# A change to a kernel

A Trainium2 kernel in Tile. Each change is traced through the code before it is run; then its result is given, and at the end why.

## The inputs

The reference program's inputs, by name, type and shape:

~~~text
x: float32 [2708, 256]
adj: int32 [2708, 2708]
L0_gnn_W: float32 [256, 256]
L0_gnn_a: float32 [512]
L0_ffn_Wg: float32 [256, 8]
L0_ffn_bg: float32 [8]
L0_ffn_W1: float32 [8, 256, 1024]
L0_ffn_b1: float32 [8, 1024]
L0_ffn_W2: float32 [8, 1024, 256]
L0_ffn_b2: float32 [8, 256]
L1_gnn_W_gcn: float32 [255, 255]
L1_gnn_W_att: float32 [256, 256]
L1_gnn_a_att: float32 [512, 1]
L1_ffn_gate_w: float32 [256, 16]
L1_ffn_gate_b: float32 [16]
L1_ffn_w1: float32 [16, 256, 512]
L1_ffn_b1: float32 [16, 512]
L1_ffn_w2: float32 [16, 512, 256]
L1_ffn_b2: float32 [16, 256]
L1_ffn_gamma: float32 [256]
L1_ffn_beta: float32 [256]
~~~

## The kernel

This version passes the check below. Parts that the changes do not touch are left out, as marked.

~~~python
import math
from contextlib import ExitStack
import concourse.bass as bass
import concourse.tile as tile
from concourse import mybir
from concourse.masks import make_identity
from concourse._compat import with_exitstack
F32 = mybir.dt.float32
F32R = mybir.dt.float32r
F8 = mybir.dt.float8e4
BF16 = mybir.dt.bfloat16
ET = mybir.EngineType
LANDED = mybir.DependencyInfo(mybir.DependencyClass.Sync, mybir.DependencyReason.DATA)
I32 = mybir.dt.int32
AF = mybir.ActivationFunctionType
OP = mybir.AluOpType
AX = mybir.AxisListType
PSUM = bass.MemoryType.PSUM
DRAM = bass.MemoryType.DRAM
P = 128
LN_EPS = 1e-5
TINY = 2.0 ** -100
MIN_NORM = 1e-15
THETA_EPS = 2.0 ** -23
LEAST = math.acosh(1.0 + THETA_EPS)
LN_TABLE = "natural_log_exp_and_others"
TANH_TABLE = "exp_and_others"
class Turns:
    def __init__(self):
        self.now, self.due = 0, []
    def start(self, piece, after=0):
        self.due.append([self.now + after, piece])
    def step(self):
        for entry in list(self.due):
            if entry[0] <= self.now:
                wait = next(entry[1], None)
                if wait is None:
                    self.due.remove(entry)
                else:
                    entry[0] = self.now + wait
        self.now += 1
    def finish(self):
        while self.due:
            self.now = max(self.now, min(entry[0] for entry in self.due))
            self.step()
@with_exitstack
def kernel_body(
    ctx: ExitStack,
# ... lines 49 to 65 left out
    L1_ffn_b1: bass.AP,
    L1_ffn_w2: bass.AP,
    L1_ffn_b2: bass.AP,
    L1_ffn_gamma: bass.AP,
    L1_ffn_beta: bass.AP,
    out: bass.AP,
):
    nc = tc.nc
    ctx.enter_context(tc.manual_schedule(engines={ET.PE, ET.Activation, ET.DVE, ET.SP}))
    N, D = x.shape
    DC = D // P
    T = -(-N // P)
    TF = N // P
    TAIL = N - TF * P
    assert D == 256 and 0 < TAIL < P and T == TF + 1
# ... lines 81 to 87 stand in the diff
    row = ctx.enter_context(tc.tile_pool(name="row", bufs=2))
    sm = ctx.enter_context(tc.tile_pool(name="scalars", bufs=1))
    dram = ctx.enter_context(tc.tile_pool(name="dram", bufs=1, space=DRAM))
    stage = {}
    def psum_stage(**tags):
        if "scope" in stage:
            stage["scope"].close()
        stage["scope"] = ExitStack()
        stage["n"] = stage.get("n", 0) + 1
        stage["pool"] = stage["scope"].enter_context(
            tc.tile_pool(name=f"psum{stage['n']}", bufs=1, space=PSUM))
        stage["tags"] = tags
    ctx.callback(lambda: stage["scope"].close())
    def ps_tile(name, tag="wide", dtype=F32):
        return stage["pool"].tile([P, 2048 // mybir.dt.size(dtype)], dtype, name=name, tag=tag,
                                  bufs=stage["tags"][tag])
    def row_tile(name, bufs):
        return row.tile([P, D], F32, name=name, tag=name, bufs=bufs)
# ... lines 106 to 112 left out
    def rows_in_chunks(name, src, pool=const, queue=nc.gpsimd):
        tl = pool.tile([P, DC, src.shape[1]], F32, name=name)
        queue.dma_start(tl, src.rearrange("(c p) f -> p c f", p=P))
        return tl
    mask_scope = ctx.enter_context(ExitStack())
    mask_t = mask_scope.enter_context(tc.tile_pool(name="mask", bufs=1)).tile(
        [P, T, W], F8, name="mask_t")
    room_scope = ExitStack()
    rooms = [room_scope.enter_context(tc.tile_pool(name=f"room{k}", bufs=1)).tile(
        [P, 4096], F32, name=f"room{k}") for k in range(2)]
    a0_scope = ExitStack()
    a0_pool = a0_scope.enter_context(tc.tile_pool(name="a0", bufs=1))
    def adj_rows(i):
        return rooms[i % 2][:, :N].bitcast(I32)
    def mask_rows(i):
        return rooms[i % 2][:, N:N + N // 2].bitcast(BF16)
    def load_adj(i, r):
        nc.sync.dma_start(adj_rows(i)[:r], adj[i * P:i * P + r, :])
    x_all = a0_pool.tile([P, T, D], F32, name="x_all")
    LAG = 4
    def load_x(t0, t1):
        nc.sync.dma_start(
            x_all[:, t0:t1, :], x[t0 * P:t1 * P, :].rearrange("(t p) d -> p t d", p=P)
        )
# ... lines 137 to 149 stand in the diff
    load_adj(*tiles[0])
    load_adj(*tiles[1])
    ident = const.tile([P, P], F32, name="ident")
    make_identity(nc, ident)
    def filled(name, value, cols=1, dtype=F32, pool=const):
        tl = pool.tile([P, cols], dtype, name=name)
        nc.gpsimd.memset(tl, value)
        return tl
    def counted(name, pattern, base, step, cols, dtype=F32):
        tl = const.tile([P, cols], dtype, name=name)
        nc.gpsimd.iota(tl, pattern=pattern, base=base, channel_multiplier=step,
                       allow_small_or_imprecise_dtypes=True)
        return tl
    eps, x_total = filled("eps", LN_EPS), filled("x_total", 0.0, D, pool=a0_pool)
    nc.scalar.preload_act_table_set(LN_TABLE)
    w0_t = a0_pool.tile([P, DC, D + 3], F32, name="w0_t")
    for c in range(DC):
        ps = ps_tile("w0_ps")
        for o in range(DC):
            nc.tensor.transpose(
                ps[:, o * P:(o + 1) * P], w0_rows[o][:, c * P:(c + 1) * P], ident
            )
        nc.scalar.copy(w0_t[:, c, :D], ps[:, :D])
    def score_weights():
# ... lines 174 to 180 left out
        for k, (which, coef) in enumerate(((1, 0.2), (1, 0.8), (0, 0.8))):
            nc.scalar.activation(w0_t[:, :, D + k], raw[:, :, which], AF.Copy, scale=coef)
    count = [0]
    def stat(n, dtype=F32):
        count[0] += 1
        small = n <= 24
        return sm.tile([P, 24 if small else 48], dtype, name=f"stat{count[0]}",
                       tag="stat" if small else "stat_w", bufs=44 if small else 8)[:, :n]
    def kept(name, fill=None, cols=T):
        tl = sm.tile([P, cols], F32, name=name)
        if fill is not None:
            nc.gpsimd.memset(tl, fill)
        return tl
    def ts(a, s1, op0, s2=None, op1=None, dtype=F32):
        o = stat(a.shape[1], dtype)
        if op1 is None:
            nc.vector.tensor_scalar(o, a, s1, None, op0=op0)
        else:
            nc.vector.tensor_scalar(o, a, s1, s2, op0=op0, op1=op1)
        return o
    def tt(a, b, op, o=None):
        o = stat(a.shape[1]) if o is None else o
        nc.vector.tensor_tensor(o, a, b, op)
        return o
    def sts(a, s, op0, b, op1, o=None):
        o = stat(a.shape[1]) if o is None else o
        nc.vector.scalar_tensor_tensor(o, a, s, b, op0=op0, op1=op1)
        return o
    def recip(a):
        o = stat(a.shape[1])
        nc.vector.reciprocal(o, a)
        return o
# ... lines 213 to 224 stand in the diff
        down = ts(k, -1.0, OP.mult, 254.0, OP.add, dtype=I32)
        scale = ts(down, 23, OP.logical_shift_left, dtype=I32).bitcast(F32)
        m = tt(tt(u, scale, OP.mult), ts(scale, -1.0, OP.add), OP.add)
        z = tt(m, recip(ts(m, 2.0, OP.add)), OP.mult)
        z2 = tt(z, z, OP.mult)
        terms = [2.0 / (2 * n + 1) for n in range(8)]
        q = ts(z2, terms[7], OP.mult)
        for c in reversed(terms[1:7]):
            q = sts(q, c, OP.add, z2, OP.mult)
        q = sts(q, terms[0], OP.add, z, OP.mult)
        return tt(ts(k, -127.0, OP.add, math.log(2.0), OP.mult), q, OP.add)
    class Norm:
        def __init__(self, name):
            self.mv = kept(f"mv_{name}", 1.0, cols=2 * T).rearrange("p (t k) -> p t k", k=2)
            self.rstd = kept(f"rstd_{name}")
        def stats(self, src, t, r):
            st = row.tile([P, 6], F32, name="bn")
            nc.vector.bn_stats(st[:r], src)
            nc.vector.bn_aggr(self.mv[:r, t, :], st[:r])
        def root(self, group):
            lo, n = group[0][0], len(group)
            o = self.rstd[:, lo:lo + n]
            nc.scalar.activation(o, self.mv[:, lo:lo + n, 1], AF.Ln, bias=eps)
            nc.scalar.activation(o, o, AF.Exp, scale=-0.5)
        def mend(self, group):
            lo, n = group[0][0], len(group)
            o = self.rstd[:, lo:lo + n]
            newton(self.mv[:, lo:lo + n, 1], o, LN_EPS, o)
        def apply(self, dst, src, t, r):
            nc.vector.tensor_scalar(dst, src, self.mv[:r, t, 0:1], self.rstd[:r, t:t + 1],
                                    op0=OP.subtract, op1=OP.mult)
        def shift(self, group):
            lo, n = group[0][0], len(group)
            return sts(self.mv[:, lo:lo + n, 0], -1.0, OP.mult, self.rstd[:, lo:lo + n], OP.mult)
        def apply_s(self, dst, src, t, r, shift):
            nc.scalar.activation(dst, src, AF.Identity, scale=self.rstd[:r, t:t + 1], bias=shift[:r])
    ln_a0 = Norm("a0")
    def turn_rows(src, r, ps=None):
        if ps is None:
            ps = ps_tile("tr_ps")[:, :D].rearrange("p (c n) -> p c n", n=P)
        for c in range(DC):
            nc.tensor.transpose(ps[:, c, :r], src[:, c * P:(c + 1) * P], ident[:r, :r])
# ... lines 267 to 271 left out
    nc.gpsimd.iota(nobody[:, D:D + 1].bitcast(I32), pattern=[[0, 1]], base=N, channel_multiplier=1)
    minus_one, half, ones_f = filled("minus_one", -1.0), filled("half", 0.5), filled("ones_f", 1.0, 32)
    ident_bf = const.tile([P, P], BF16, name="ident_bf")
    nc.gpsimd.tensor_copy(ident_bf, ident)
    nc.gpsimd.memset(mask_t[:, TF, :], 1.0)
    nc.gpsimd.memset(mask_t[:, :TF, N:], 0.0)
    wg0 = rows_in_chunks("wg0", L0_ffn_Wg)
    wg1 = rows_in_chunks("wg1", L1_ffn_gate_w)
    E0, E1 = L0_ffn_Wg.shape[1], L1_ffn_gate_w.shape[1]
    bg0 = broadcast_rows("bg0", L0_ffn_bg, 0, E0)
    bg1 = broadcast_rows("bg1", L1_ffn_gate_b, 0, E1)
    w1x = const.tile([P, DC, 2 * D], F32, name="w1x")
    rank = {E: counted(f"rank{E}", [[-1, E]], E, 0, E) for E in (E0, E1)}
    tri = filled("tri", 1.0, P, BF16)
    nc.gpsimd.affine_select(out=tri, in_=tri, pattern=[[1, P]], compare_op=OP.is_gt,
                            fill=0.0, base=0, channel_multiplier=-1)
    ones_bf = filled("ones_bf", 1.0, P, BF16)
    valid = filled("valid", 1.0, T)
    nc.gpsimd.affine_select(out=valid, in_=valid, pattern=[[-P, T]], compare_op=OP.is_gt,
                            fill=0.0, base=N, channel_multiplier=-1)
# ... lines 292 to 298 left out
    def sums_d(name, zero=False):
        t = dram.tile([N + P, D], F32, name=name)
        if zero:
            nc.sync.dma_start(t[:TF * P, :].rearrange("(t p) d -> p t d", p=P),
                              nobody[:, :D].unsqueeze(1).to_broadcast([P, TF, D]))
            nc.sync.dma_start(t[TF * P:N, :], nobody[:TAIL, :D])
        nc.sync.dma_start(t[N:, :], nobody[:, :D])
        return t
    class Router:
        def __init__(self, layer, E, groups, w_gate, b_gate):
            self.w_gate, self.b_gate, self.E, self.layer = w_gate, b_gate, E, layer
            self.blocks = NB = blocks_of(E)
            self.rows_d = dram.tile([NB * P, RW], F32, name=f"rows_d{layer}")
            self.logits = sm.tile([P, T, E], F32, name=f"logits{layer}")
            nc.gpsimd.memset(self.logits, 0.0)
            self.hot = sm.tile([P, T, 2, E], BF16, name=f"hot{layer}")
            self.place = sm.tile([P, T, 2], I32, name=f"place{layer}")
            self.tail = sm.tile([P, T, 3], F32, name=f"tail{layer}")
            nc.gpsimd.iota(self.tail.bitcast(I32)[:, :, 0], pattern=[[P, T]], base=0,
                           channel_multiplier=1)
            self.room, self.page, self.next = (
                kept(f"{name}{layer}", 0.0, E) for name in ("room", "page", "next"))
# ... lines 321 to 323 left out
        def fill(self, lo=0, hi=None):
            hi = self.blocks if hi is None else min(hi, self.blocks)
            nc.sync.dma_start(self.rows_d[lo * P:hi * P, :].rearrange("(b p) d -> p b d", p=P),
                              nobody.unsqueeze(1).to_broadcast([P, hi - lo, RW]))
        def turn(self, two):
            ps = ps_tile("tr_ps").rearrange("p (t c n) -> p t c n", c=DC, n=P)
            for q, (t, r) in enumerate(two):
                turn_rows(self.rows[t][:r, :D], r, ps[:, q])
            self.xt[two[0][0]] = ps
        def evict(self, two):
            ps = self.xt.pop(two[0][0])
            xt = row.tile([P, 2, DC, P], F32, name="xts", bufs=2)
            if two[1][1] == P:
                nc.scalar.copy(xt, ps)
            else:
                for q, (t, r) in enumerate(two):
                    nc.scalar.copy(xt[:, q, :, :r], ps[:, q, :, :r])
            for q, (t, r) in enumerate(two):
                self.xt[t] = xt[:, q]
        def gate(self, two):
            ps = ps_tile("gate_ps")[:, :2 * self.E].rearrange("p (t e) -> p t e", e=self.E)
            for q, (t, r) in enumerate(two):
                project(ps[:r, q], self.xt.pop(t), self.w_gate, r)
            self.ps[two[0][0]] = ps
        def take(self, two):
            ps = self.ps.pop(two[0][0])
            for q, (t, r) in enumerate(two):
                nc.vector.tensor_tensor(self.logits[:r, t, :], ps[:r, q], self.b_gate[:r], OP.add)
        def scratch(self, n):
            return row_tile("junk", 4)[:, :n * self.E]
        def pick(self, group, k):
            E, lo, n = self.E, group[0][0], len(group)
            hi = lo + n
# ... lines 357 to 359 left out
            seen = self.logits[:, lo:hi]
            if k == 0:
                self.top, first = stat(n), self.tail[:, lo:hi, 1]
                top = self.top
            else:
                rest = tiled(self.scratch(n))
                nc.vector.scalar_tensor_tensor(rest, self.hot[:, lo:hi, 0], -3e38, seen,
                                               op0=OP.mult, op1=OP.add)
                seen, top, first = rest, stat(n), stat(n)
# ... lines 369 to 373 left out
            if group[-1][1] < P:
                nc.vector.tensor_tensor(first, first, valid[:, lo:hi], OP.mult)
            nc.vector.tensor_tensor(self.hot[:, lo:hi, k], order,
                                    first.unsqueeze(2).to_broadcast([P, n, E]), OP.is_equal)
            if k == 1:
                nc.vector.tensor_tensor(self.tail[:, lo:hi, 2], self.top, top, OP.subtract)
# ... lines 380 to 400 left out
        def number(self, group):
# ... lines 402 to 406 left out
            def small(name, dtype=F32):
                return row.tile([P, E], dtype, name=name, tag=f"{name}{E}", bufs=2)
            def wide(a):
                return a.unsqueeze(1).to_broadcast([P, 2 * n, E])
            over, pages, ends = small("over"), small("pages", I32), self.ends[:, g]
            v.tensor_tensor(over, sums, self.room, OP.subtract)
            v.tensor_scalar(pages, over, 0.0, P - 1.0, op0=OP.max, op1=OP.add)
            v.tensor_scalar(pages, pages, 7, 7, op0=OP.logical_shift_right,
                            op1=OP.logical_shift_left)
            v.tensor_tensor_scan(ends, pages, pages, self.ends[:, g - 1, E - 1:] if g else 0.0,
                                 op0=OP.add, op1=OP.bypass)
            jump = small("jump")
            v.tensor_tensor(jump, ends, pages, OP.subtract)
            v.tensor_tensor(jump, jump, self.page, OP.subtract)
# ... lines 421 to 423 left out
            v.tensor_tensor(at, ps, wide(self.next), OP.add)
            v.tensor_tensor(past, past, wide(jump), OP.mult)
            v.tensor_tensor(at, at, past, OP.add)
            v.tensor_tensor(at, at, hot, OP.mult)
            with nc.allow_low_precision(reason="whole numbers below 2 ** 24"):
                v.tensor_reduce(self.place[:, lo:lo + n].rearrange("p t k -> p (t k)"), at, AX.X,
                                OP.add)
            v.copy_predicated(self.page, pages, ends)
            v.tensor_tensor(self.room, pages, over, OP.subtract)
            v.tensor_tensor(self.next, self.page, self.room, OP.subtract)
            for t, r in group:
                for k in range(2):
# ... lines 436 to 439 left out
                    for other in self.moves:
                        tc.declare_no_dep(ins.ins, other, reason="every row has its place")
                    self.moves.append(ins.ins)
                del self.rows[t]
        def whose(self, name):
            NB, E, G = self.blocks, self.E, len(self.groups)
            whole, each = stat(1), stat(1)
            junk = row.tile([P, G * E], F32, name="ended", tag=f"ended{E}", bufs=1)
# ... lines 448 to 453 left out
            mine = sts(whole[:NB], -float(E), OP.mult, each[:NB], OP.add, stat(1)[:NB])
            ps = ps_tile(name)[:, :NB]
            nc.tensor.matmul(ps, mine.to_broadcast([NB, P]), ident[:NB, :NB],
                             start=True, stop=True)
            return ps
    def parts_of(name, b2):
        E = b2.shape[0]
        whole = [a0_pool.tile([P, D], F32, name="xn", bufs=4) for _ in range(2)]
        part = [a0_pool.tile([P, D], F32, name="xt", bufs=3)[:, :P].bitcast(BF16) for _ in range(3)]
# ... lines 463 to 465 left out
        for k in range(3):
            a = whole[k % 2]
            nc.gpsimd.tensor_copy(part[k], a)
            if k < 2:
                nc.gpsimd.tensor_tensor(whole[1 - k % 2], a, part[k], OP.subtract)
        res = const.tile([P, D], BF16, name=name)
        for k in range(3):
            nc.gpsimd.tensor_copy(res[32 * k:32 * k + 32], part[k][32 * k:32 * k + 32])
        return res
    b2_parts = []
    class Experts:
        def __init__(self, layer, router, w1, b1, w2, func, sums, rooms):
            self.layer, self.router, self.w1, self.w2 = layer, router, w1, w2
            self.func, self.sums, self.b1 = func, sums, b1
            _, _, self.F = w1.shape
            self.FC, self.NB = self.F // P, router.blocks
# ... lines 482 to 488 left out
        def table(self, ps, name, pool):
            tl = pool.tile([1, self.NB], I32, name=f"{name}{self.layer}")
# ... lines 491 to 507 left out
        def fetch(self, b):
            xg = self.pool.tile([P, RW], F32, name="xg", bufs=8)
            ins = nc.sync.dma_start(xg, self.router.rows_d[b * P:(b + 1) * P, :])
            for other in self.router.moves:
                tc.add_manual_dep(ins.ins, other.name, LANDED, reason="any group's row")
            self.rows[b] = xg
        def tables(self):
# ... lines 515 to 522 left out
            nc.vector.tensor_scalar(self.mine, ps, -1.0, float(self.router.E), op0=OP.mult,
                                    op1=OP.add)
# ... lines 525 to 534 left out
        def weigh(self, b):
            xg = self.rows[b]
            side, w = (self.pool.tile([P, 1], F32, name=nm, bufs=3) for nm in ("side", "w"))
            nc.vector.tensor_scalar(side, xg[:, D + 1:D + 2], self.mine[:, b:b + 1], -0.5,
                                    op0=OP.is_equal, op1=OP.add)
# ... lines 540 to 552 left out
        def outputs(self, b, ht, w):
# ... lines 554 to 560 left out
            nc.vector.tensor_scalar(w, w, 0.5, 0.5, op0=OP.mult, op1=OP.add)
            yo = self.pool.tile([P, D], F32, name="yo", bufs=4)
            nc.vector.tensor_scalar(yo, ps[:, :D], w, None, op0=OP.mult)
            nc.gpsimd.indirect_dma_start(
                out=self.sums[b % len(self.sums)][:, :], in_=yo, in_offset=None,
                out_offset=bass.IndirectOffsetOnAxis(ap=self.rows.pop(b)[:, D:D + 1].bitcast(I32),
                                                     axis=0), compute_op=OP.add)
        def run(self, pool, aside=lambda: None, beside=lambda b: None):
            self.pool = pool
            self.add_room(pool.tile([P, 2 * DC * self.F], F32, name="room2"))
            self.b1_rows = pool.tile(list(self.b1.shape), F32, name=f"b1_{self.layer}")
# ... lines 572 to 593 left out
    router0 = Router(0, E0, pairs, wg0, bg0)
    ln_f0 = Norm("f0")
    g_all = a0_pool.tile([P, T, D + 3], F32, name="g_all0")
    e_bc = a0_pool.tile([P, W], F32, name="e_bc")
    nc.gpsimd.memset(g_all[:, TF, D:], 0.0)
    nc.gpsimd.memset(g_all[:, TF, D:D + 1], TINY)
    KT = TAIL + 1
    xts, accs, zs, mts = {}, {}, {}, {}
    def front(t, r):
        xn = a0_pool.tile([P, D], F32, name="xn", bufs=4)
        ln_a0.apply(xn[:r], x_all[:r, t, :], t, r)
        nc.gpsimd.tensor_tensor(x_total[:r], x_total[:r], xn[:r], OP.add)
        yield 1
        ps = turn_rows(xn[:r], r)
# ... lines 608 to 611 left out
        ps = ps_tile("h_ps", "acc")
        project(ps[:r, :D + 3], xt, w0_t, r)
        yield 1 if t < TF else 2
        nc.scalar.activation(g_all[:r, t, D:], ps[:r, D:D + 3], AF.Exp)
        nc.scalar.activation(g_all[:r, t, :D], ps[:r, :D], AF.Copy, scale=g_all[:r, t, D:D + 1])
        if t % 2:
            yield 1
            yield from front_spread(pairs[t // 2])
    def front_mean():
        ps = ps_tile("total_ps", "acc")[:, :DC * 32].rearrange("p (c n) -> p c n", n=32)
# ... lines 622 to 627 left out
        mean = ps_tile("mean_ps", "acc")
        project(mean[:32, :D], total, w0_t[:, :, :D], 32)
        yield 1
        nc.scalar.activation(g_all[:32, TF, :D], mean[:32, :D], AF.Copy, scale=TINY / N)
    def front_spread(pair):
        ps = ps_tile("e_ps", "acc")
        for k, (t, r) in enumerate(pair):
            nc.tensor.transpose(ps[:, k * P:k * P + r],
                                g_all[:r, t, D + 2:D + 3].to_broadcast([r, P]), ident[:r, :r])
        yield 1
        lo = pair[0][0] * P
        n = (len(pair) - 1) * P + pair[-1][1]
        nc.vector.tensor_copy(e_bc[:, lo:lo + n], ps[:, :n])
    def mask_turn(i, r, part):
        ps = ps_tile("mt_ps", "mt", BF16).rearrange("p (c n) -> p c n", n=P)
        for k, (c, w) in enumerate(tiles[8 * part:8 * part + 8]):
            nc.tensor.transpose(ps[:w, k, :r], mask_rows(i)[:r, c * P:c * P + w], ident_bf[:r, :r])
        mts[i, part] = ps
    def mask_keep(i, r, part):
        ps, cs = mts.pop((i, part)), tiles[8 * part:8 * part + 8]
        full = sum(w == P for _, w in cs)
        lo = cs[0][0]
        nc.scalar.copy(mask_t[:, lo:lo + full, i * P:i * P + r], ps[:, :full, :r],
                       saturate=False)
        if full < len(cs):
            nc.scalar.copy(mask_t[:TAIL, TF, i * P:i * P + r], ps[:TAIL, full, :r], saturate=False)
    def mask_tile(i, r, first, turn, keep):
        nc.vector.tensor_scalar(mask_rows(i)[:r], adj_rows(i)[:r], 0.0, None, op0=OP.is_gt)
        if i + 2 < T:
            load_adj(*tiles[i + 2])
        yield first
        for part in range(3):
            mask_turn(i, r, part)
            yield keep
            mask_keep(i, r, part)
            yield turn - keep
    def weigh(pair, j):
        k = P if j < TF else KT
        lo, n = pair[0][0] * P, (len(pair) - 1) * P + pair[-1][1]
# ... lines 667 to 670 left out
        nc.vector.scalar_tensor_tensor(z[:k, :n], zr[:k, :n], 1.0, mask_t[:k, j, lo:lo + n],
                                       op0=OP.add, op1=OP.mult)
        zs[pair[0][0], j] = z
    def gather(pair, j):
        k = P if j < TF else KT
        z = zs.pop((pair[0][0], j))
        for q, (i, r) in enumerate(pair):
            if j == 0:
                accs[i] = ps_tile("att_ps", "acc")
            nc.tensor.matmul(accs[i][:r, :D + 1], z[:k, q * P:q * P + r], g_all[:k, j, :D + 1],
                             start=(j == 0), stop=(j == TF))
    def close0(pair, ahead, behind):
        for i, r in pair:
            ps = accs.pop(i)
            ri = row.tile([P, 1], F32, name="rinv")
            nc.vector.reciprocal(ri[:r], ps[:r, D:D + 1])
            nc.vector.scalar_tensor_tensor(x_all[:r, i, :], ps[:r, :D], ri[:r], x_all[:r, i, :],
                                           op0=OP.mult, op1=OP.add)
# ... lines 689 to 695 left out
        for t, r in pair:
            router0.rows[t] = a0_pool.tile([P, RW], F32, name="xr", bufs=6)
            ln_f0.apply(router0.rows[t][:r, :D], x_all[:r, t, :], t, r)
            yield 1
        yield ahead - 1
        router0.turn(pair)
        yield behind
        router0.evict(pair)
        yield ahead
        router0.gate(pair)
        yield behind
        router0.take(pair)
        router0.pick(pair, 0)
        yield 1
        router0.pick(pair, 1)
        yield ahead
        router0.rank(pair)
# ... lines 713 to 729 stand in the diff
    def deviations(group):
        ln_a0.root(group)
        yield 1
# ... lines 733 to 744 stand in the diff
            turns.start(front_mean())
        if step == START:
            sums0 += [sums_d(f"sums0_{k}", zero=k == 1) for k in range(2)]
        if step >= START:
            k, j = divmod(step - START, T)
            weigh(pairs[k], j)
            late.append((pairs[k], j))
            if len(late) > LAG:
                gather(*late.pop(0))
            if j == LAG - 1 and k > 0:
                turns.start(close0(pairs[k - 1], LAG, 3), 3)
            if k + 1 < len(pairs) and j in (0, 11):
                nxt = pairs[k + 1]
                if j // 11 < len(nxt):
                    turns.start(mask_tile(*nxt[j // 11], 4, 4, 3))
# ... lines 760 to 763 left out
        turns.step()
    for last in late:
        gather(*last)
    turns.start(close0(pairs[-1], 0, 0))
    turns.finish()
# ... lines 769 to 780 left out
    def combine_weights(w_gcn, w_gcn_t, att_x, a1_j):
        for c in range(DC):
# ... lines 783 to 787 left out
            for o in range(DC):
                nc.tensor.transpose(ps[:, o * P:(o + 1) * P], w_gcn[:, o, c * P:(c + 1) * P],
                                    ident)
# ... lines 791 to 797 left out
    with tc.tile_pool(name="experts0", bufs=1) as pool:
        l1_weights = load_combined(pool)
        experts0.run(pool, lambda: combine_weights(*l1_weights))
    room_scope.close()
    stage.pop("scope").close()
    acc_scope = ExitStack()
    acc_pool = acc_scope.enter_context(tc.tile_pool(name="psum_acc", bufs=1, space=PSUM))
    def acc_tile():
        return acc_pool.tile([P, 512], F32, name="att_ps", tag="acc", bufs=3)
    psum_stage(tr=2, u=3)
    side = mask_scope.enter_context(tc.tile_pool(name="side", bufs=1))
    h_all = side.tile([P, T, D + 1], F32, name="h_all1")
    nc.gpsimd.memset(h_all[:, TF, :], 0.0)
    att_scope = ExitStack()
    att = att_scope.enter_context(tc.tile_pool(name="att1", bufs=1))
    halves = [att.tile([P, T, D + 2], F32R, name=f"half{k}") for k in range(2)]
# ... lines 814 to 821 stand in the diff
        m = att.tile([P, HALF, P], F32R, name="wide_mask", bufs=4)
        src = mask_t[:, part * HALF:(part + 1) * HALF, i * P:(i + 1) * P]
        if part:
            nc.gpsimd.tensor_copy(m, src)
        else:
            nc.scalar.copy(m, src)
        wide_masks[i, part] = m
    ln_a1 = Norm("a1")
    c0, scale, p_all, p_scale = kept("c0", 1.0), kept("scale"), kept("p_all"), kept("p_scale")
    norms = kept("norms", 1.0, 2 * T).rearrange("p (k t) -> p k t", k=2)
    def fetch_rows(tl, src, group):
        full = [t for t, r in group if r == P]
        if full:
            lo = full[0] * P
            nc.sync.dma_start(tl[:, :len(full)], src[lo:lo + len(full) * P, :].rearrange(
                "(t p) d -> p t d", p=P))
        if len(full) < len(group):
            nc.sync.dma_start(tl[:TAIL, len(full)], src[TF * P:N, :])
    x_d = dram.tile([N, D], F32, name="x_d")
    def keep_rows(src, pair):
# ... lines 842 to 844 left out
        else:
            for q, (t, r) in enumerate(pair):
                nc.sync.dma_start(x_d[t * P:t * P + r, :], src[:r, q])
    def project1(pair):
        xa = h_all[:, pair[0][0]:pair[0][0] + 2, :D]
        xb = side.tile([P, 2, D], F32, name="xp", bufs=4)
        fetch_rows(xa, sums0[0], pair)
        fetch_rows(xb, sums0[1], pair)
        yield 3
        if pair[1][1] == P:
            nc.gpsimd.tensor_tensor(xa, xa, xb, OP.add)
        else:
            for q, (t, r) in enumerate(pair):
                nc.gpsimd.tensor_tensor(xa[:r, q], xa[:r, q], xb[:r, q], OP.add)
        yield 1
        keep_rows(xa, pair)
        for q, (t, r) in enumerate(pair):
# ... lines 862 to 866 left out
        xp = [side.tile([P, RW], F32, name="xr", bufs=14)[:, :D] for _ in pair]
        for q, (t, r) in enumerate(pair):
            ln_a1.apply(xp[q][:r], xa[:r, q], t, r)
        yield 1
        ps = ps_tile("tr_ps", "tr").rearrange("p (t c n) -> p t c n", c=DC, n=P)
        for q, (t, r) in enumerate(pair):
# ... lines 873 to 875 left out
        xt = row.tile([P, 2, DC, P], F32, name="xts", bufs=2)
        if pair[1][1] == P:
            nc.scalar.copy(xt, ps)
        else:
            for q, (t, r) in enumerate(pair):
                nc.scalar.copy(xt[:, q, :, :r], ps[:, q, :, :r])
        for q, (t, r) in enumerate(pair):
            nc.scalar.activation(row_tile("junk", 4)[:r, 1:], xp[q][:r, 1:], AF.Square,
                                 accum_out=norms[:r, 0, t:t + 1])
        yield 1
        us = []
        for q, (t, r) in enumerate(pair):
            us.append(ps_tile("u_ps", "u"))
            project(us[q][:r], xt[:, q], w1x, r)
        yield 1
        for q, (t, r) in enumerate(pair):
# ... lines 892 to 897 stand in the diff
        v = stat(3 * n)
        sts(d, 2.0, OP.add, d, OP.mult, v[:, :n])
        nc.vector.tensor_scalar(v[:, n:].rearrange("p (k t) -> p k t", k=2), norms[:, :, lo:hi],
                                MIN_NORM * MIN_NORM, None, op0=OP.max)
        y = stat(3 * n)
        nc.scalar.activation(y, v, AF.Ln)
        nc.scalar.activation(y, y, AF.Exp, scale=-0.5)
        yield 1
        y = newton(v, y)
        u = tt(tt(v[:, :n], y[:, :n], OP.mult), d, OP.add)
        f = tt(log1p(u), y[:, n:2 * n], OP.mult)
        wx = tt(tt(v[:, 2 * n:], y[:, 2 * n:], OP.mult), f, OP.mult)
        part = sts(wx, LEAST, OP.max, recip(ts(wx, MIN_NORM, OP.max)), OP.mult)
        tt(part, f, OP.mult, scale[:, lo:hi])
        score = tt(scale[:, lo:hi], h_all[:, lo:hi, D], OP.mult)
        nc.scalar.activation(p_all[:, lo:hi], score, AF.Exp)
        yield 1
        tt(p_all[:, lo:hi], scale[:, lo:hi], OP.mult, p_scale[:, lo:hi])
# ... lines 916 to 927 stand in the diff
                                       halves[0][:r, t, :D].bitcast(F32),
                                       op0=OP.mult, op1=OP.subtract)
    def split_h(lo, hi):
        for t, r in tiles[lo:hi]:
            split(t, r, h_all[:r, t, :D], p_scale[:r, t:t + 1])
    def sum_up(i, j):
        k = P if j < TF else KT
        if i not in accs:
            accs[i] = acc_tile()
        for half_k in halves:
            nc.tensor.matmul(accs[i][:, :D + 2], wide_masks[i, j // HALF][:k, j % HALF, :],
                             half_k[:k, j, :], start=(j == 0 and half_k is halves[0]),
                             stop=(j == TF and half_k is halves[1]))
    def add_h(mean, lo, hi):
        for t, r in tiles[lo:hi]:
            nc.tensor.matmul(mean[:32, :D], scale[:r, t:t + 1].to_broadcast([r, 32]),
                             h_all[:r, t, :D], start=t == 0, stop=t == TF)
# ... lines 945 to 951 stand in the diff
        turns.step()
        if k in (12, 14):
# ... lines 954 to 994 stand in the diff
        nc.scalar.activation(th[:r], lo[:r], AF.Tanh, scale=-0.5)
        nc.scalar.activation(ex[:r], lo[:r], AF.Exp, scale=-1.0)
        yield 1
        nc.vector.scalar_tensor_tensor(lo[:r], ex[:r], 1.0, th[:r], op0=OP.add, op1=OP.mult)
        nc.vector.scalar_tensor_tensor(emb[:r, t, :], ps[:r, :D], ri[:r], lo[:r],
# ... lines 1000 to 1008 stand in the diff
        xq = []
        for k in range(0, n, 2):
            xp = side.tile([P, 2, D], F32, name="xp", bufs=4)
            fetch_rows(xp, x_d, group[k:k + 2])
            xq += [xp[:, 0], xp[:, 1]]
        sq = emb_sq[:, lo:hi]
        v = stat(2 * n)
        nc.vector.tensor_scalar(v[:, :n], sq, MIN_NORM * MIN_NORM, None, op0=OP.max)
        nc.vector.tensor_scalar(v[:, n:], sq, 1.0, None, op0=OP.add)
# ... lines 1018 to 1026 stand in the diff
            nc.scalar.activation(emb[:r, t, 1:], emb[:r, t, 1:], AF.Tanh, scale=inward[:r, q:q + 1])
            nc.scalar.activation(row_tile("junk", 4)[:r, 1:], emb[:r, t, 1:], AF.Square, scale=0.5,
                                 bias=half[:r], accum_out=sig_sq[:r, t:t + 1])
            yield 1
        yield 1
        y = rsqrt(sig_sq[:, lo:hi])
        s_n, e = tt(sig_sq[:, lo:hi], y, OP.mult), stat(n)
        nc.scalar.activation(e, s_n, AF.Exp)
# ... lines 1035 to 1051 stand in the diff
            router1.rows[t] = side.tile([P, RW], F32, name="xr", bufs=14)
# ... lines 1053 to 1061 stand in the diff
        yield 8
        router1.rank(group)
        yield 3
        router1.number(group)
    def logits1(two):
        router1.turn(two)
        yield 2
        router1.evict(two)
        yield 2
        router1.gate(two)
        yield 2
        router1.take(two)
    for i in range(2, T):
        for part in range(4):
            for j in range(T * part // 4, T * (part + 1) // 4):
# ... lines 1077 to 1083 stand in the diff
                widen(i + 1, 1)
            turns.step()
        turns.start(finish1(*tiles[i]))
    att_scope.close()
    rooms1 = [ctx.enter_context(tc.tile_pool(name=f"room1_{k}", bufs=1)).tile(
        [P, 2048], F32, name=f"room1_{k}") for k in range(2)]
    experts1 = Experts(1, router1, L1_ffn_w1, L1_ffn_b1, L1_ffn_w2, AF.Relu, sums1, rooms1)
    experts1.load_first(sm)
    turns.finish()
    stage.pop("scope").close()
    acc_scope.close()
    psum_stage(wide=5, acc=3)
    gamma_beta = ctx.enter_context(tc.tile_pool(name="gamma_beta", bufs=1))
    gamma = broadcast_rows("gamma", L1_ffn_gamma, 0, D, pool=gamma_beta)
    beta = broadcast_rows("beta", L1_ffn_beta, 0, D, pool=gamma_beta)
    def add_beta(b):
        if 4 <= b < 4 + T:
            t, r = tiles[b - 4]
            nc.gpsimd.tensor_tensor(x1[:r, t, :], x1[:r, t, :], beta[:r], OP.add)
# ... lines 1103 to 1118 stand in the diff
        ln_y.root(chunk)
        yield 1
# ... lines 1121 to 1131 stand in the diff
    for chunk in chunks:
        turns.start(last1(chunk))
        turns.step()
    turns.finish()
_INS = [
    "x", "adj", "L0_gnn_W", "L0_gnn_a", "L0_ffn_Wg", "L0_ffn_bg", "L0_ffn_W1", "L0_ffn_b1",
    "L0_ffn_W2", "L0_ffn_b2", "L1_gnn_W_gcn", "L1_gnn_W_att", "L1_gnn_a_att", "L1_ffn_gate_w",
    "L1_ffn_gate_b", "L1_ffn_w1", "L1_ffn_b1", "L1_ffn_w2", "L1_ffn_b2", "L1_ffn_gamma",
    "L1_ffn_beta",
]
def kernel(**inputs):
    import numpy as _np
    import concourse.bacc as _bacc
    import concourse.tile as _tile
    from concourse import mybir as _mybir
    from concourse.bass_utils import run_bass_kernel_spmd as _run
    nc = _bacc.Bacc("TRN2", target_bir_lowering=False, num_devices=1)
    arrays, args = {}, []
    for name in _INS:
        a = _np.ascontiguousarray(_np.asarray(inputs[name]))
        arrays[f"in_{name}_dram"] = a
        args.append(nc.dram_tensor(f"in_{name}_dram", a.shape, _mybir.dt.from_np(a.dtype),
                                   kind="ExternalInput").ap())
    args.append(nc.dram_tensor("out_0_dram", inputs["x"].shape, _mybir.dt.float32,
# ... lines 1156 to 1160 left out
~~~

## The check

Each version is built for the chip and then run in the instruction-level simulator with its race detector on. The run must end, and the outputs must be finite and agree with the reference within bounds. A version can fail by a data race, a semaphore race, a deadlock, NaN or inf, wrong values, a read of memory that it has not written, or a refusal by the build. The simulator fills memory that was never written with NaN and refuses most reads of bytes that still belong to an earlier tile. Tile gives a tile its slot at its first write; tiles of one tag take their slots in the order in which the code first writes them, while other ready work may be reordered; a deadlock over slots is found when the kernel is built.

## Change 1, to the kernel above

~~~diff
--- before.py
+++ after.py
@@ -81,7 +81,8 @@
     tiles = [(t, P if t < TF else TAIL) for t in range(T)]
     pairs = [tiles[k:k + 2] for k in range(0, T, 2)]
     chunks = [tiles[k:k + 4] for k in range(0, T, 4)]
-    octets = [tiles[0:8], tiles[8:16], tiles[16:20], tiles[20:]]
+    firsts = [tiles[0:2], tiles[2:4]] + chunks[1:]
+    sixes = [tiles[k:k + 6] for k in range(0, T, 6)]
     W = T * P
     RW = D + 3
     const = ctx.enter_context(tc.tile_pool(name="const", bufs=1))
@@ -137,13 +138,14 @@
     def z_tile(name):
         return a0_pool.tile([P, 2 * P], F32, name=name, tag="z", bufs=LAG + 3)
     w0_rows, a0 = [z_tile("w0_rows") for _ in range(DC)], [z_tile("a0") for _ in range(2)]
+    load_x(0, 2)
     for o in range(DC):
         nc.sync.dma_start(w0_rows[o], L0_gnn_W[o * P:(o + 1) * P, :])
-    load_x(0, 2)
+    load_x(2, 4)
     for k in range(2):
         nc.sync.dma_start(a0[k], bass.AP(tensor=L0_gnn_a.tensor, offset=L0_gnn_a.offset + k * D,
                                          ap=[[0, P], [1, D]]))
-    load_x(2, 6)
+    load_x(4, 6)
     load_x(6, 12)
     load_x(12, TF)
     nc.sync.dma_start(x_all[:TAIL, TF, :], x[TF * P:N, :])
@@ -213,12 +215,12 @@
     def newton(v, y, plus=0.0, o=None):
         h = sts(sts(v, plus, OP.add, y, OP.mult), -0.5, OP.mult, y, OP.mult)
         return sts(h, 1.5, OP.add, y, OP.mult, o)
-    def rsqrt(v):
+    def rsqrt(v, o=None):
         shifted = ts(v.bitcast(I32), 1, OP.logical_shift_right, dtype=I32)
         y = ts(shifted, -1.0, OP.mult, float(0x5F3759DF), OP.add, dtype=I32).bitcast(F32)
-        for _ in range(3):
+        for _ in range(2):
             y = newton(v, y)
-        return y
+        return newton(v, y, o=o)
     def log1p(u):
         t = ts(u, 1.0, OP.add)
         k = ts(t.bitcast(I32), 23, OP.logical_shift_right, dtype=I32)
@@ -713,17 +715,17 @@
         yield behind
         router0.number(pair)
     turns = Turns()
-    for k in range(0, router0.blocks, 10):
-        router0.fill(k, k + 10)
     sums0 = []
     experts0 = Experts(0, router0, L0_ffn_W1, L0_ffn_b1, L0_ffn_W2, AF.Gelu, sums0, rooms)
     def mask_first(k):
         yield from mask_tile(*tiles[k], 1, 2, 1)
-    turns.start(mask_first(0), 8)
-    turns.start(mask_first(1), 14)
+    fills = {0: 2, 11: 1, 16: 2}
+    filled_to = 0
+    turns.start(mask_first(0), 10)
+    turns.start(mask_first(1), 15)
     late, read = [], 0
     def read_tile():
-        group = next(g for g in chunks if g[0][0] <= read <= g[-1][0])
+        group = next(g for g in firsts if g[0][0] <= read <= g[-1][0])
         ln_a0.stats(x_all[:group[read - group[0][0]][1], read, :], *group[read - group[0][0]])
         if read == group[-1][0]:
             turns.start(deviations(group))
@@ -733,12 +735,15 @@
         ln_a0.mend(group)
     START = T - 1
     for step in range(START + T * len(pairs)):
-        while read < min(T, 4 + 2 * step):
+        for _ in range(fills.get(step, 0)):
+            router0.fill(filled_to, filled_to + 10)
+            filled_to += 10
+        while read < min(T, 2 + 2 * step):
             read_tile()
             read += 1
         if step == 0:
+            turns.step()
             score_weights()
-            turns.step()
         if step < T:
             turns.start(front(*tiles[step]))
         if step == T:
@@ -814,8 +819,6 @@
     zeros = filled("zeros", 0.0, T, pool=att)
     tiny = filled("tiny", TINY, pool=att)
     nc.scalar.preload_act_table_set(LN_TABLE)
-    for half_k in halves:
-        nc.vector.tensor_copy(half_k[:, :, D + 1], zeros)
     HALF = T // 2
     wide_masks = {}
     def widen(i, part):
@@ -892,6 +895,8 @@
             nc.scalar.activation(row_tile("junk", 4)[:r, 1:], us[q][:r, :D - 1], AF.Square,
                                  accum_out=norms[:r, 1, t:t + 1])
             nc.scalar.copy(h_all[:r, t, :], us[q][:r, D - 1:])
+    def minus(v):
+        nc.vector.tensor_scalar(v[..., 1:], v[..., :1].bitcast(F32), -1.0, None, op0=OP.mult)
     def factors1(lo, n):
         hi = lo + n
         d = ts(c0[:, lo:hi], -1.0, OP.add, THETA_EPS, OP.max)
@@ -916,12 +921,17 @@
         nc.vector.tensor_copy(halves[0][:, lo:hi, D], p_all[:, lo:hi])
         nc.vector.tensor_tensor(halves[1][:, lo:hi, D], p_all[:, lo:hi],
                                 halves[0][:, lo:hi, D].bitcast(F32), OP.subtract)
+        for half_k in halves:
+            minus(half_k[:, lo:hi, D:])
         if hi == T:
-            nc.vector.tensor_copy(halves[0][:32, TF, D:D + 1], tiny[:32, :1])
-            nc.vector.tensor_copy(halves[1][:32, TF, D:D + 1], zeros[:32, :1])
-            nc.vector.tensor_copy(halves[0][:TAIL, TF, D:D + 1], p_all[:TAIL, TF:T])
-            nc.vector.tensor_tensor(halves[1][:TAIL, TF, D:D + 1], p_all[:TAIL, TF:T],
-                                    halves[0][:TAIL, TF, D:D + 1].bitcast(F32), OP.subtract)
+            last = [half_k[:, TF, D:] for half_k in halves]
+            nc.vector.tensor_copy(last[0][:32, :1], tiny[:32, :1])
+            nc.vector.tensor_copy(last[1][:32, :1], zeros[:32, :1])
+            nc.vector.tensor_copy(last[0][:TAIL, :1], p_all[:TAIL, TF:T])
+            nc.vector.tensor_tensor(last[1][:TAIL, :1], p_all[:TAIL, TF:T],
+                                    last[0][:TAIL, :1].bitcast(F32), OP.subtract)
+            for half in last:
+                minus(half[:32])
     def split(t, r, src, by):
         nc.scalar.activation(halves[0][:r, t, :D], src, AF.Copy, scale=by)
         nc.vector.scalar_tensor_tensor(halves[1][:r, t, :D], src, by,
@@ -945,7 +955,7 @@
     turns = Turns()
     widen(0, 1)
     widen(1, 1)
-    FIRST = 16
+    FIRST = 12
     for k in range(len(pairs) + 11):
         if k < len(pairs):
             turns.start(project1(pairs[k]))
@@ -954,41 +964,40 @@
             widen(k // 2 - 6, 0)
         if k == FIRST // 2 + 10:
             turns.start(factors1(0, FIRST))
-    split_h(0, 8)
+        if k >= FIRST // 2 + 12:
+            lo = 4 * (k - FIRST // 2 - 12)
+            split_h(lo, lo + 4)
+    split_h(lo + 4, FIRST)
     turns.start(factors1(FIRST, T - FIRST))
-    turns.step()
-    turns.step()
-    split_h(8, FIRST)
     turns.finish()
     psum_stage(wide=5)
     mean = ps_tile("mean_ps")
     for j in range(FIRST):
         for i in range(2):
             sum_up(i, j)
-        if j == 8:
-            add_h(mean, 0, FIRST)
-    split_h(FIRST, TF)
-    for t in range(FIRST, TF):
-        for i in range(2):
-            sum_up(i, t)
-    add_h(mean, FIRST, T)
+    add_h(mean, 0, T)
+    split_h(FIRST, FIRST + 4)
+    widen(2, 0)
+    split_h(FIRST + 4, TF)
     nc.scalar.preload_act_table_set(TANH_TABLE)
     split(TF, 32, mean[:32, :D], TINY / N)
     split(TF, TAIL, h_all[:TAIL, TF, :D], p_scale[:TAIL, TF:T])
-    widen(2, 0)
+    for t in range(FIRST, T):
+        for i in range(2):
+            sum_up(i, t)
     widen(2, 1)
     emb = h_all[:, :, :D]
     emb_sq, sig_sq = kept("emb_sq", 1.0), kept("sig_sq", 32.0)
-    router1 = Router(1, E1, octets, wg1, bg1)
+    router1 = Router(1, E1, sixes, wg1, bg1)
     router1.fill()
     sums1 = [sums_d(f"sums1_{k}", zero=k == 1) for k in range(2)]
     x1 = emb
     ln_f1, ln_y = Norm("f1"), Norm("y")
     def finish1(t, r):
         ps = accs.pop(t)
-        ri, ni = (row.tile([P, 1], F32, name=nm) for nm in ("rinv", "ninv"))
-        nc.vector.reciprocal(ri[:r], ps[:r, D:D + 1])
-        nc.vector.tensor_scalar(ni[:r], ri[:r], -1.0, None, op0=OP.mult)
+        inv = row.tile([P, 2], F32, name="inv")
+        nc.vector.reciprocal(inv[:r], ps[:r, D:D + 2])
+        ri, ni = inv[:, :1], inv[:, 1:]
         lo, ex = (side.tile([P, D], F32, name=nm, bufs=2) for nm in ("lo", "ex"))
         th = row_tile("junk", 4)
         nc.scalar.activation(lo[:r], ps[:r, :D], AF.Relu, scale=ni[:r])
@@ -1000,9 +1009,20 @@
                                        op0=OP.mult, op1=OP.max)
         yield 1
         nc.scalar.activation(ex[:r, 1:], emb[:r, t, 1:], AF.Square, accum_out=emb_sq[:r, t:t + 1])
-        group = next((g for g in octets if g[-1][0] == t), None)
+        group = next((g for g in sixes if g[-1][0] == t), None)
         if group is not None:
             turns.start(points1(group), 1)
+    def log_of(w):
+        bits = ts(w.bitcast(I32), 2.0 ** -23 * math.log(2.0), OP.mult,
+                  -(127 - 0.043) * math.log(2.0), OP.add)
+        for _ in range(2):
+            e = stat(w.shape[1])
+            nc.scalar.activation(e, bits, AF.Exp)
+            yield 2
+            part = tt(tt(w, e, OP.subtract), recip(tt(w, e, OP.add)), OP.mult)
+            bits = sts(part, 2.0, OP.mult, bits, OP.add)
+            yield 1
+        return bits
     def points1(group):
         lo, n = group[0][0], len(group)
         hi = lo + n
@@ -1018,9 +1038,9 @@
         y = rsqrt(v)
         yield 1
         roots = tt(v, y, OP.mult)
-        u = tt(tt(sq, recip(ts(roots[:, n:], 1.0, OP.add)), OP.mult), roots[:, :n], OP.add)
-        yield 1
-        inward = sts(log1p(u), LEAST, OP.max, y[:, :n], OP.mult)
+        u = tt(roots[:, :n], roots[:, n:], OP.add)
+        yield 1
+        inward = sts((yield from log_of(u)), LEAST, OP.max, y[:, :n], OP.mult)
         inward = ts(inward, 0.5, OP.mult)
         yield 1
         for q, (t, r) in enumerate(group):
@@ -1035,17 +1055,20 @@
         yield 1
         ie = recip(e)
         out_half = sts(tt(e, ie, OP.subtract), 0.25, OP.mult, y, OP.mult)
-        cosh2 = tt(e, ie, OP.add)
+        cosh = ts(tt(e, ie, OP.add), 0.5, OP.mult)
         for q, (t, r) in enumerate(group):
             by = out_half[:r, q:q + 1]
-            nc.vector.tensor_scalar(emb[:r, t, 1:], emb[:r, t, 1:], by, by, op0=OP.mult, op1=OP.add)
-            nc.vector.tensor_tensor(x1[:r, t, 1:], xq[q][:r, 1:], emb[:r, t, 1:], OP.add)
-            nc.vector.scalar_tensor_tensor(x1[:r, t, 0:1], cosh2[:r, q:q + 1], 0.5, xq[q][:r, 0:1],
-                                           op0=OP.mult, op1=OP.add)
+            nc.gpsimd.tensor_scalar(xq[q][:r, 1:], xq[q][:r, 1:], by, None, op0=OP.add)
+            nc.gpsimd.tensor_scalar(x1[:r, t, 0:1], xq[q][:r, 0:1], cosh[:r, q:q + 1], None,
+                                    op0=OP.add)
+        yield 2
+        for q, (t, r) in enumerate(group):
+            nc.vector.scalar_tensor_tensor(x1[:r, t, 1:], emb[:r, t, 1:], out_half[:r, q:q + 1],
+                                           xq[q][:r, 1:], op0=OP.mult, op1=OP.add)
             ln_f1.stats(x1[:r, t, :], t, r)
             yield 1
         dev = ln_f1.rstd[:, lo:hi]
-        nc.vector.tensor_copy(dev, rsqrt(ts(ln_f1.mv[:, lo:hi, 1], LN_EPS, OP.add)))
+        rsqrt(ts(ln_f1.mv[:, lo:hi, 1], LN_EPS, OP.add), dev)
         shift = ln_f1.shift(group)
         yield 1
         for q, (t, r) in enumerate(group):
@@ -1053,9 +1076,9 @@
             ln_f1.apply_s(router1.rows[t][:r, :D], x1[:r, t, :], t, r, shift[:, q:q + 1])
             nc.sync.dma_start(sums1[0][t * P:t * P + r, :], router1.rows[t][:r, :D])
             if q % 2:
-                turns.start(logits1(group[q - 1:q + 1]), 3)
+                turns.start(logits1(group[q - 1:q + 1]), 4)
                 yield 1
-        yield 10
+        yield 11
         router1.pick(group, 0)
         yield 1
         router1.pick(group, 1)
@@ -1077,7 +1100,6 @@
                 sum_up(i, j)
             if i == 2 and part == 0:
                 for old in range(2):
-                    sum_up(old, TF)
                     turns.start(finish1(*tiles[old]), old)
             if part == 0 and i + 1 < T:
                 widen(i + 1, 0)
@@ -1103,16 +1125,17 @@
     with tc.tile_pool(name="experts1", bufs=1) as pool:
         experts1.run(pool, beside=add_beta)
     psum_stage(wide=8)
-    final = ctx.enter_context(tc.tile_pool(name="final", bufs=1))
+    y_all = mask_t.rearrange("p t w -> p (t w)").bitcast(F32)[:, :2 * T * D].rearrange(
+        "p (k t d) -> p k t d", k=2, d=D)
+    for chunk in chunks:
+        lo = chunk[0][0]
+        for k in range(2):
+            fetch_rows(y_all[:, k, lo:lo + len(chunk)], sums1[k], chunk)
     def last1(chunk):
-        n = len(chunk)
-        ya, yb = (final.tile([P, 4, D], F32, name=nm, bufs=3) for nm in ("ya", "yb"))
-        fetch_rows(ya, sums1[0], chunk)
-        fetch_rows(yb, sums1[1], chunk)
         ys = [ps_tile("y_ps")[:, :D] for _ in chunk]
         for q, (t, r) in enumerate(chunk):
-            for k, part in enumerate((ya, yb)):
-                nc.tensor.matmul(ys[q][:r], ident[:r, :r], part[:r, q], start=k == 0, stop=k == 1)
+            for k in range(2):
+                nc.tensor.matmul(ys[q][:r], ident[:r, :r], y_all[:r, k, t], start=k == 0, stop=k == 1)
         yield 1
         for q, (t, r) in enumerate(chunk):
             ln_y.stats(ys[q][:r], t, r)
@@ -1121,11 +1144,12 @@
         ln_y.mend(chunk)
         shift = ln_y.shift(chunk)
         for q, (t, r) in enumerate(chunk):
-            ln_y.apply_s(ya[:r, q], ys[q][:r], t, r, shift[:, q:q + 1])
-            nc.gpsimd.tensor_tensor(ya[:r, q], ya[:r, q], gamma[:r], OP.mult)
+            y = y_all[:r, 0, t]
+            ln_y.apply_s(y, ys[q][:r], t, r, shift[:, q:q + 1])
+            nc.gpsimd.tensor_tensor(y, y, gamma[:r], OP.mult)
         yield 1
         for q, (t, r) in enumerate(chunk):
-            nc.vector.tensor_tensor(x1[:r, t, :], x1[:r, t, :], ya[:r, q], OP.add)
+            nc.vector.tensor_tensor(x1[:r, t, :], x1[:r, t, :], y_all[:r, 0, t], OP.add)
             nc.sync.dma_start(out[t * P:t * P + r, :], x1[:r, t, :])
     nc.scalar.preload_act_table_set(LN_TABLE)
     turns = Turns()
~~~

### Trace

1. Hunks in order.
- Groups: `octets` goes; `firsts` and `sixes` arrive.
- Loads of `x_all` are reordered (0-2, 2-4, 4-6).
- `rsqrt` gains an output `o`.
- `router0.fill` is spread over steps 0, 11 and 16 (`fills`); mask starts move to 10 and 15; reads begin with two tiles; `turns.step()` precedes `score_weights()`.
- Zeroing of column `D + 1` of `halves` goes; `minus` writes that column instead.
- `FIRST` goes from 16 to 12; `split_h` moves into the `k` loop; `widen(2, 0)` and the `sum_up` calls move.
- `finish1` takes both reciprocals from PSUM columns D and D+1.
- `log_of` replaces `log1p` in `points1`; residual sums move to `nc.gpsimd`.
- Late delays change; `sum_up(old, TF)` goes.
- `ya`, `yb` become `y_all`, a view of `mask_t`.

2. Sizes. The old `octets` has a nonempty `tiles[20:]`, so T > 20. `project1` and `evict` index `pair[1]`, so T is even. `adj_rows` and `mask_rows` need N + N/2 <= 4096 words, so N <= 2730 and T <= 22. Hence T = 22, TF = 21, `len(pairs)` = 11, HALF = 11. `sixes` has groups of 6, 6, 6, 4, all even, so `logits1(group[q - 1:q + 1])` always gets two tiles. `firsts` covers 0-1, 2-3, 4-7 and so on, without a gap.

3. Fills. `filled_to` goes 0, 20, 30, 50. The old loop covered `router0.blocks` in tens. `blocks_of` is left out; 2N/128 is about 42 plus expert padding, so five fills of ten are plausible, with `hi` clipped by `min`. The count cannot be settled from the printed lines. It stays a small risk.

4. Loads and reads. At step 0 tiles 0 and 1 are read, then `turns.step()` runs `ln_a0.root` for group 0-1. `front(0)` starts afterwards. `load_x(0, 2)` is issued before any statistic, and Tile makes the statistics wait for the DMA. This closes.

5. Column D+1. `minus(half_k[:, lo:hi, D:])` writes `v[..., 1:]` from `v[..., :1]` after column D is written by `tensor_copy` or the subtraction. For tile TF, `minus(half[:32])` follows the `tiny` and tail writes. The `sum_up` of D+2 columns therefore has its bytes written, and `ps[:, D+1]` is the negated denominator. `reciprocal(inv[:r], ps[:r, D:D + 2])` has a single PSUM input and an SBUF output, legal for VectorE under the Trainium skill's PSUM page. This closes.

6. The `k` loop. Is `p_scale` written before the moved `split_h` reads it? `turns = Turns()` sets `now` to 0, and the loop holds one `turns.step()` per trip, so the step in trip k runs with `now` = k and leaves k+1. `if k == FIRST // 2 + 10` is 6 + 10 = 16, and it stands after that trip's step. So `factors1(0, 12)` becomes due at 17.

7. Pieces of `factors1`. The first piece, up to the first `yield 1` (the Ln and Exp of `y`), runs in trip 17. The second, `newton` up to `nc.scalar.activation(p_all[:, lo:hi], score, AF.Exp)`, runs in trip 18 and stops at the second `yield 1`. The third begins `tt(p_all[:, lo:hi], scale[:, lo:hi], OP.mult, p_scale[:, lo:hi])`; it is the only writer of `p_scale` and runs in trip 19.

8. The reader. `if k >= FIRST // 2 + 12` is k >= 18. In trip 18, after that trip's step, `lo = 4 * (18 - 6 - 12)` = 0 and `split_h(0, 4)` is written. It calls `split(t, r, h_all[:r, t, :D], p_scale[:r, t:t + 1])`, whose first line is `nc.scalar.activation(halves[0][:r, t, :D], src, AF.Copy, scale=by)`. At that place in the program `p_scale` has no write at all: `kept("p_scale")` is called without `fill`, so there is no memset either. The read comes one trip before the write.

9. Cross-check against the passing code. With `FIRST` = 16 the start was k = 18, the pieces ran in trips 19, 20 and 21 (the last trip is 11 + 11 - 1 = 21), and `split_h(0, 8)` stood after the loop. The same count shows the old order was just sufficient, which confirms it.

10. Could scheduling reorder it? ACT and DVE are in `tc.manual_schedule`, and dependencies follow the order of the code. A read traced before a write becomes write-after-read, so the write of trip 19 waits for the read and not the other way round. No schedule puts the value there first.

11. Other trips. Trip 19 runs the third piece, then `split_h(4, 8)`: right. Trip 20 splits 8-11: right. Trip 21 gives `lo` = 12 and `split_h(12, 16)`, although `factors1(12, 10)` starts only after the loop, so `p_scale[:, 12:16]` is unwritten too. `split_h(lo + 4, FIRST)` is then `split_h(16, 12)`, empty. Tiles 12-15 are split again later by `split_h(FIRST, FIRST + 4)`; tiles 0-3 are not. Their halves keep what the unwritten scale gave and enter every `sum_up` with j = 0 to 3.

12. `widen(2, 0)`. The tag has `bufs=4`, with (0,1), (1,1), (0,0), (1,0) live. Part 0 is last used at j = 10, inside `range(FIRST)`, so a slot frees before the ACT copy needs it. The old text also widened (2, 0) while `sum_up(old, TF)` still held part 1, so slots come from whichever is free. This closes without a cycle.

13. `factors1(12, 10)` now asks for `stat(30)`, tag `stat_w` with 8 slots. One call writes v, y and three from `newton`, five in all; the first call has finished by then. This closes.

14. `points1`. `nc.gpsimd.tensor_scalar` takes SBUF operands only, so the PSUM ban does not apply. `u = roots0 + roots1` is sinh plus cosh, and `log_of` refines ln u by two steps from an estimate in the bits, which matches the old `log1p` of the same quantity less one.

15. `y_all`. 2·22·256·4 = 45,056 bytes against T·W = 22·2816 = 61,952 bytes in `mask_t`: it fits. The mask's last readers are the `widen` copies, and it is one tile, so Tile orders the DMA writes after them. The unused rows of the tail are not read, since `y_all[:r, k, t]` is cut to r. This closes.

16. Weighing. The fault of step 8 is certain on every schedule: ScalarE takes `p_scale[:, 0:4]` as its scale before the tile's first write. It appears either as a read of a tile with no bytes written, or, if that is let through, as NaN in `halves` for tiles 0-3. The read itself is met first, so the forecast is a read of memory never written, with NaN as the alternative label.

Verdict before the run: it reads memory that it has not written, or goes out of bounds (chance of passing: 3 in 100).

### Result

The version read memory that it had not written, or went out of bounds.

~~~text
RuntimeError: Attempt to read data for sbuf tensor p_scale_7685 (id: 1183) accessed memory that's uninitialized
~~~

## Trying a fix

Steps 7, 8 and 11 found it: the message's `p_scale` is read by `split_h` in trip 18, before the only write of its columns 0 to 11 in trip 19, and from column 12 on in trip 21. The repair moves the bound and the offset of `lo` together from 12 to 13.

~~~diff
--- before.py
+++ after.py
@@ -965,6 +965,6 @@
         if k == FIRST // 2 + 10:
             turns.start(factors1(0, FIRST))
-        if k >= FIRST // 2 + 12:
-            lo = 4 * (k - FIRST // 2 - 12)
+        if k >= FIRST // 2 + 13:
+            lo = 4 * (k - FIRST // 2 - 13)
             split_h(lo, lo + 4)
     split_h(lo + 4, FIRST)
~~~

Trips 19, 20 and 21 now split tiles 0-3, 4-7 and 8-11, each after the third piece of `factors1(0, 12)`; the closing `split_h(12, 12)` is empty. No tile and no slot is added. The run had reached layer 1, so the five fills likely suffice. What remains is what the fault may have hidden: `log_of`, the negated column and the `y_all` view, which all read as sound. Chance of passing: 87 in 100.

The patched version passed the check.

The run confirms that two changed numbers cure the fault; the patched version was not run on a chip. Trip 19 holds the only write of columns 0 to 11 of `p_scale`; columns 12 to 21 are written by the second `factors1`, after the loop. Each `split_h` of the loop now follows its writer, and no hunk is taken back; the splits merely stand one trip later. The calls could instead stand after the loop, at the cost of that interleaving. `log_of`, the fills and `y_all` passed only together with the rest, so none is proven alone.

## Why change 1 failed

The rule is that a read traced before a write cannot see that write's value, since dependencies follow the order of the code; here no earlier write of those bytes exists. It comes from the code order, and the run's report agrees with it. Before the change, the first `split_h` stood after the loop, where all pieces of the first `factors1` had been written.

A chip would be harmed (not run): `halves` for tiles 0-3 would be scaled by leftover bytes, and no later line splits those tiles again.

The trace in hindsight. The forecast was right. Steps 6 to 8 decided it. Step 1 says too much of the residual sums: in `points1` the adding of `by` and the sum of column 0 move to `nc.gpsimd`, but the sum for columns 1 on is still made on VectorE, by `nc.vector.scalar_tensor_tensor`. The second early read, in step 11, is real by the same count; the patched version lacks it, since its trip 21 splits 8-11. Step 3 rested on the left-out `blocks_of` and left its doubt open; the patched version keeps those fills, so the check does not object to them. The closings of steps 5, 12, 13, 14 and 15 likewise concern lines that the patched version keeps.

To carry over. When code that consumes a staged generator's result moves inside the loop that steps the generator, count the trip in which the producing piece runs, including whether `start` stands before or after that trip's `step()`, and check that no consuming trip comes earlier, the first and the last included, and that a consumer in that same trip stands after its `step()`.
